# A change to a kernel

A Trainium2 kernel in Tile. Each change is traced through the code before it is run; then its result is given, and at the end why.

## The reference

~~~python
import numpy as np
import jax
import jax.numpy as jnp
def _softmax(x, axis=-1):
    return jax.nn.softmax(x, axis=axis)
def _gelu(x):
    return jax.nn.gelu(x, approximate=True)
def _silu(x):
    return jax.nn.silu(x)
def _sigmoid(x):
    return jax.nn.sigmoid(x)
def _layernorm(x, axis=-1, eps=1e-05):
    m = jnp.mean(x, axis=axis, keepdims=True)
    v = jnp.var(x, axis=axis, keepdims=True)
    return (x - m) / jnp.sqrt(v + eps)
def _scatter_add(tgt, idx, src, axis=0):
    return tgt.at[idx].add(src)
def _segment_sum(src, seg, n):
    return jax.ops.segment_sum(src, seg, n)
kernel_name = 'mk_recurrent_d1_jaxref_r2_63b9a3'
def setup_inputs(seed: int=0):
    np.random.seed(seed)
    _w = jnp.asarray
    def _L0_attn_setup():
        import jax, jax.numpy as jnp
        import numpy as np
        import math
        B, L, D, N = (8, 2048, 512, 16)
        key = jax.random.key(seed)
        k1, k2, k3, k4, k5, k6 = jax.random.split(key, 6)
        return {'x': jax.random.normal(k1, (B, L, D), dtype=jnp.float32), 'delta': jax.random.normal(k2, (D, N, 1), dtype=jnp.float32), 'alpha': jax.random.normal(k3, (D, N, 1), dtype=jnp.float32), 'beta': jax.random.normal(k4, (D, N, 1), dtype=jnp.float32), 'gamma': jax.random.normal(k5, (D, N), dtype=jnp.float32), 'omega': jax.random.normal(k6, (D,), dtype=jnp.float32)}
    _L0_attn_in = _L0_attn_setup()
    def _L0_ffn_setup():
        import jax, jax.numpy as jnp
        import numpy as np
        D_MODEL = 512
        NUM_EXPERTS = 8
        TOP_K = 2
        key = jax.random.key(seed)
        ks = jax.random.split(key, 5)
        scale = 1.0 / np.sqrt(D_MODEL)
        x = jax.random.normal(ks[0], (4, 1024, D_MODEL), dtype=jnp.float32)
        We = jax.random.uniform(ks[1], (NUM_EXPERTS, D_MODEL, D_MODEL), jnp.float32, -scale, scale)
        be = jax.random.uniform(ks[2], (NUM_EXPERTS, D_MODEL), jnp.float32, -scale, scale)
        Wg = jax.random.uniform(ks[3], (NUM_EXPERTS, D_MODEL), jnp.float32, -scale, scale)
        bg = jax.random.uniform(ks[4], (NUM_EXPERTS,), jnp.float32, -scale, scale)
        return {'x': x, 'We': We, 'be': be, 'Wg': Wg, 'bg': bg}
    _L0_ffn_in = _L0_ffn_setup()
    _d = {'L0_attn_x': _L0_attn_in['x'], 'L0_attn_delta': _L0_attn_in['delta'], 'L0_attn_alpha': _L0_attn_in['alpha'], 'L0_attn_beta': _L0_attn_in['beta'], 'L0_attn_gamma': _L0_attn_in['gamma'], 'L0_attn_omega': _L0_attn_in['omega'], 'L0_ffn_We': _L0_ffn_in['We'], 'L0_ffn_be': _L0_ffn_in['be'], 'L0_ffn_Wg': _L0_ffn_in['Wg'], 'L0_ffn_bg': _L0_ffn_in['bg']}
    _x0 = _d['L0_attn_x']
    _d['L0_attn_x'] = jax.random.normal(jax.random.fold_in(jax.random.key(seed), 1), (2, 4096, 512), dtype=_x0.dtype)
    del _x0
    return _d
def reference(L0_attn_x, L0_attn_delta, L0_attn_alpha, L0_attn_beta, L0_attn_gamma, L0_attn_omega, L0_ffn_We, L0_ffn_be, L0_ffn_Wg, L0_ffn_bg):
    def _L0_attn_ref(x, delta, alpha, beta, gamma, omega):
        import jax, jax.numpy as jnp
        import numpy as np
        import math
        B, L, D, N = (8, 2048, 512, 16)
        b, l, d = x.shape
        n_state = gamma.shape[-1]
        scale = math.sqrt(1.0 / n_state)
        residual = x * omega
        xt = jnp.swapaxes(x, -1, -2)
        p = jax.nn.sigmoid(delta)
        a = jax.nn.sigmoid(alpha)
        q = 1.0 - p * a
        t = jnp.arange(l, dtype=x.dtype)
        vander = t[None, None, :] * jnp.log(q)
        kernel = p * beta * jnp.exp(vander)
        k = jnp.einsum('dnl,dn->dl', kernel, gamma * scale)
        n_fft = 2 * l
        k_f = jnp.fft.rfft(k, n=n_fft)
        x_f = jnp.fft.rfft(xt, n=n_fft)
        out = jnp.fft.irfft(x_f * k_f, n=n_fft)[..., :l]
        return jnp.swapaxes(out, -1, -2) + residual
    def _L0_ffn_ref(x, We, be, Wg, bg):
        import jax, jax.numpy as jnp
        import numpy as np
        D_MODEL = 512
        NUM_EXPERTS = 8
        TOP_K = 2
        B, S, D = x.shape
        xf = x.reshape(-1, D)
        gate_logits = xf @ Wg.T + bg
        topk_vals, topk_idx = jax.lax.top_k(gate_logits, TOP_K)
        gate_w = jax.nn.softmax(topk_vals, axis=-1)
        all_out = jnp.einsum('nd,ehd->neh', xf, We) + be
        sel = jnp.take_along_axis(all_out, topk_idx[:, :, None], axis=1)
        out = jnp.sum(sel * gate_w[:, :, None], axis=1)
        return out.reshape(B, S, D)
    x = L0_attn_x
    xn = _layernorm(x, axis=-1)
    s = _L0_attn_ref(xn, L0_attn_delta, L0_attn_alpha, L0_attn_beta, L0_attn_gamma, L0_attn_omega)
    g = _silu(_L0_ffn_ref(xn, L0_ffn_We, L0_ffn_be, L0_ffn_Wg, L0_ffn_bg))
    x = x + s * g
    return x
_drawn_inputs = setup_inputs
def setup_inputs(seed=0):
    import zlib
    import numpy as np
    out = dict(_drawn_inputs(seed))
    spreads = {}
    factors = {'L0_ffn_be': 4.592}
    for name, (base, spread) in spreads.items():
        noise = np.random.default_rng([zlib.crc32(name.encode()), seed]).standard_normal(out[name].shape)
        drawn = base * np.exp(spread * noise) if base else spread * noise
        out[name] = jnp.asarray(drawn.astype(out[name].dtype))
    for name, factor in factors.items():
        out[name] = (out[name] * factor).astype(out[name].dtype)
    return out
~~~

## The kernel

This version passes the check below. Lines that stand in the diff are not repeated here, as marked.

~~~python
from contextlib import ExitStack
import concourse.bass as bass
import concourse.tile as tile
from concourse import mybir
# ... lines 5 to 15 stand in the diff
    tc: tile.TileContext,
    x: bass.AP,
    x_rev: bass.AP,
    params: bass.AP,
    omega: bass.AP,
    w_e: bass.AP,
    b_e: bass.AP,
    w_g: bass.AP,
    b_g: bass.AP,
    out: bass.AP,
# ... lines 26 to 78 stand in the diff
            nc.vector.tensor_mul(q, pa[:, 0, :], pa[:, 1, :])
            nc.vector.tensor_scalar(q, q, -1.0, 1.0, ALU.mult, ALU.add)
            nc.scalar.activation(lnq, q, AF.Ln)
            nc.vector.tensor_mul(coef, pa[:, 0, :], par[:, 2, :])
            nc.vector.scalar_tensor_tensor(
                coef, par[:, 3, :], float(N) ** -0.5, coef, ALU.mult, ALU.mult
            )
            kp = su.tile([P, KD, 2 * P], FP)
            nc.gpsimd.memset(kp, 0.0)
            for dt in range(KD):
                k = kp[:, dt, P - 1 : 2 * P - 1]
                for n in range(N):
                    i = G + dt * N + n
                    e = su2.tile([P, P], FP)
                    nc.scalar.activation(e, steps[:, 0:P], AF.Exp, scale=lnq[:, i : i + 1])
                    nc.vector.scalar_tensor_tensor(
                        k, e, coef[:, i : i + 1], k, ALU.mult, ALU.add
                    )
                nc.vector.tensor_add(k[:, 0:1], k[:, 0:1], om[:, dt : dt + 1])
            nc.sync.dma_start(out=k_dram.rearrange("(dt p) m -> p dt m", p=P), in_=kp)
            own = su.tile([P, GD], FP)
            nc.gpsimd.memset(own, 1.0)
            nc.gpsimd.affine_select(
                out=own, in_=own, compare_op=ALU.is_ge, fill=0.0,
                base=0, pattern=[[-N, GD]], channel_multiplier=1,
            )
            nc.gpsimd.affine_select(
                out=own, in_=own, compare_op=ALU.is_ge, fill=0.0,
                base=N - 1, pattern=[[N, GD]], channel_multiplier=-1,
            )
            nc.vector.tensor_mul(
                coef_m,
# ... lines 111 to 153 stand in the diff
            nc.gpsimd.memset(a[:, :, :, 0:1], 0.0)
# ... lines 155 to 161 stand in the diff
                in_=bass.AP(src.tensor, src.offset, [[1, P], [2 * P, GD], [1, P]]),
            )
            powers = small.tile([P, P + 1], FP)
            nc.scalar.activation(powers, steps, AF.Exp, scale=lnq[:, g : g + 1])
            pw = ps_w.tile([P, P], FP)
            nc.tensor.transpose(pw, powers[:, 0:P], ident)
            w = work.tile([P, P], FP)
            nc.vector.tensor_copy(w, pw)
# ... lines 170 to 176 stand in the diff
                add[:, :, :, 1:CB],
# ... lines 178 to 184 stand in the diff
            s = work.tile([P, GD * C], FP)
            nc.vector.tensor_tensor_scan(
# ... lines 187 to 302 stand in the diff
):
    import numpy as np
    import concourse.bacc as bacc
    from concourse.bass_utils import run_bass_kernel_spmd
    x = np.asarray(L0_attn_x)
    B, L, D = x.shape
    N = np.asarray(L0_attn_gamma).shape[-1]
    NE = np.asarray(L0_ffn_We).shape[0]
    C, KD = B * L // P, D // P
    def two_layouts(a):
        a = np.asarray(a).reshape(D, N)
# ... lines 314 to 330 stand in the diff
    arrays = {f"in_{k}": np.ascontiguousarray(a) for k, a in arrays.items()}
    nc = bacc.Bacc("TRN2", target_bir_lowering=False, num_devices=1)
    args = [
# ... lines 334 to 340 stand in the diff
    return r.results[0]["out_0"].reshape(B, L, D)
~~~

## The check

Each version is built for the chip and then run in the instruction-level simulator with its race detector on. The run must end, and the outputs must be finite and agree with the reference within bounds. A version can fail by a data race, a semaphore race, a deadlock, NaN or inf, wrong values, a read of memory that it has not written, or a refusal by the build. The simulator fills memory that was never written with NaN and refuses most reads of bytes that still belong to an earlier tile. Tile gives a tile its slot at its first write; tiles of one tag take their slots in the order in which the code first writes them, while other ready work may be reordered; a deadlock over slots is found when the kernel is built. The race detector takes semaphore waits and drains, with what follows from them, as order. Queue order serves between TensorE's matmuls and transposes, except in the row-tile case below; on another engine it does not order a compute instruction's write after an earlier compute instruction's read, whatever the distance. It also counts as data races, when nothing orders them, two engines on one PSUM bank and 32-partition quadrant, reads included; two matmuls from different row tiles of one tiling mode into one bank and quadrant; and two Pool instructions in which different Q7 cores both read or both write the same 16 partitions, the cores being counted from each operand's start partition. A wait on an engine's compute instruction covers its earlier compute instructions. Most reads of SBUF or PSUM bytes last written under another tensor's name are refused, padding included.

## Change 1, to the kernel above

~~~diff
--- before.py
+++ after.py
@@ -5,11 +5,16 @@
 from concourse.masks import make_identity
 from concourse._compat import with_exitstack
 FP = mybir.dt.float32
+BF = mybir.dt.bfloat16
 U32 = mybir.dt.uint32
+I32 = mybir.dt.int32
 AF = mybir.ActivationFunctionType
 ALU = mybir.AluOpType
+AX = mybir.AxisListType
 P = 128
 EPS = 1e-5
+SX = 8
+NOWHERE = float(1 << 20)
 @with_exitstack
 def tile_ssm_then_moe(
     ctx: ExitStack,
@@ -26,53 +31,65 @@
     n_batch: int,
 ):
     nc = tc.nc
-    C, _, D = x.shape
+    C, _, D = x_rev.shape
+    T = C * P
     NE = w_e.shape[0]
     KD = D // P
     N = params.shape[2] * P // (2 * D)
     GD = P // N
     G = D // GD
     CB = C // n_batch
-    HALF = NE // 2
+    NT = C + NE - 1
+    QD = D // 4
+    GQ = QD // GD
     PSUM = bass.MemoryType.PSUM
     const = ctx.enter_context(tc.tile_pool(name="const", bufs=1))
-    psum_stats = ctx.enter_context(tc.tile_pool(name="psum_stats", bufs=1, space=PSUM))
     dram = ctx.enter_context(tc.tile_pool(name="dram", bufs=1, space=bass.MemoryType.DRAM))
-    xs = const.tile([P, D, C], FP)
-    w_lo = const.tile([P, HALF, KD, D], FP)
+    k_dram = dram.tile([D, 2 * P], FP)
+    s_dram = dram.tile([T, D + SX], FP)
+    y_dram = dram.tile([NT * P, D], FP)
     ident = const.tile([P, P], FP)
-    be_sb = const.tile([NE, D], FP)
-    wg_sb = const.tile([P, KD, NE], FP)
-    gate_c = const.tile([P, 2, NE], FP)
-    mean_rstd = psum_stats.tile([P, 2, C], FP)
-    k_dram = dram.tile([D, 2 * P], FP)
+    x_idx = [const.tile([P, NT], U32, name=f"x_idx{r}") for r in range(2)]
+    y_idx = const.tile([P, NT], U32)
+    o_idx = const.tile([P, NT], U32)
+    e_idx = [const.tile([P, NT], I32, name=f"e_idx{r}") for r in range(2)]
     make_identity(nc, ident)
-    nc.gpsimd.iota(
-        gate_c[:, 1, :], pattern=[[1, NE]], base=0, channel_multiplier=0,
-        allow_small_or_imprecise_dtypes=True,
-    )
+    def bc(ap, *shape):
+        return ap.to_broadcast(list(shape))
     with ExitStack() as ab:
         abc = ab.enter_context(tc.tile_pool(name="ab_const", bufs=1))
-        ld = ab.enter_context(tc.tile_pool(name="ab_load", bufs=4))
-        small = ab.enter_context(tc.tile_pool(name="ab_small", bufs=3))
+        ps_l = ab.enter_context(tc.tile_pool(name="ps_l", bufs=1, space=PSUM))
+        quarters = ab.enter_context(tc.tile_pool(name="quarters", bufs=5))
+        xs = [quarters.tile([P, QD, C], FP, tag="q", name=f"xs{i}") for i in range(4)]
         steps = abc.tile([P, P + 1], FP)
         carry = abc.tile([P, GD * n_batch, CB], FP)
-        flip = abc.tile([P, P], FP)
         eps = abc.tile([P, 1], FP)
         lnq = abc.tile([P, 2 * G], FP)
         coef = abc.tile([P, 2 * G], FP)
         coef_m = abc.tile([P, G, GD], FP)
-        stats = abc.tile([P, 2, C], FP)
+        stats = abc.tile([P, C, 4], FP)
+        wg_sb = abc.tile([P, KD, NE], FP)
+        gate_b = abc.tile([P, NE], FP)
+        flip = abc.tile([P, P], FP)
+        lg = ps_l.tile([P, C, NE], FP)
         nc.gpsimd.iota(
             steps, pattern=[[1, P + 1]], base=0, channel_multiplier=0,
             allow_small_or_imprecise_dtypes=True,
         )
         nc.gpsimd.memset(eps, EPS)
-        with tc.tile_pool(name="setup", bufs=1) as su, tc.tile_pool(name="setup2", bufs=3) as su2:
+        with ExitStack() as ph0:
+            su = ph0.enter_context(tc.tile_pool(name="setup", bufs=1))
+            su2 = ph0.enter_context(tc.tile_pool(name="setup2", bufs=2))
+            ld = ph0.enter_context(tc.tile_pool(name="x_load", bufs=2))
+            small = ph0.enter_context(tc.tile_pool(name="small", bufs=2))
+            xtp = ph0.enter_context(tc.tile_pool(name="xnT", bufs=2))
+            ps_t = ph0.enter_context(tc.tile_pool(name="ps_t", bufs=3, space=PSUM))
             par = su.tile([P, 4, 2 * G], FP)
             om = su.tile([P, KD], FP)
             nc.sync.dma_start(out=par, in_=params)
             nc.sync.dma_start(out=om, in_=omega)
+            nc.sync.dma_start(out=wg_sb, in_=w_g)
+            nc.sync.dma_start(out=gate_b, in_=b_g.to_broadcast([P, NE]))
             pa = su.tile([P, 2, 2 * G], FP)
             q = su.tile([P, 2 * G], FP)
             nc.scalar.activation(pa, par[:, 0:2, :], AF.Sigmoid)
@@ -111,43 +128,196 @@
                 own.unsqueeze(1).to_broadcast([P, G, GD]),
                 coef[:, 0:G].unsqueeze(2).to_broadcast([P, G, GD]),
             )
-        nc.gpsimd.memset(carry, 1.0)
-        nc.gpsimd.memset(carry[:, :, 0:1], 0.0)
-        nc.gpsimd.memset(flip, 0.0)
+            nc.gpsimd.memset(carry, 1.0)
+            nc.gpsimd.memset(carry[:, :, 0:1], 0.0)
+            nc.gpsimd.memset(flip, 0.0)
+            nc.gpsimd.affine_select(
+                out=flip, in_=flip, compare_op=ALU.not_equal, fill=1.0,
+                base=1 - P, pattern=[[1, P]], channel_multiplier=1,
+            )
+            LC = 4
+            for c in range(0, C, LC):
+                xt = ld.tile([P, LC, D], FP, tag="ld")
+                nc.sync.dma_start(out=xt, in_=x_rev[c : c + LC].rearrange("c p d -> p c d"))
+                st = small.tile([P, LC, 6], FP)
+                mv = small.tile([P, LC, 2], FP)
+                for i in range(LC):
+                    nc.vector.bn_stats(st[:, i, :], xt[:, i, :])
+                    nc.vector.bn_aggr(mv[:, i, :], st[:, i, :])
+                rstd = stats[:, c : c + LC, 3]
+                nc.vector.tensor_copy(stats[:, c : c + LC, 2], mv[:, :, 0])
+                nc.scalar.activation(rstd, mv[:, :, 1], AF.Sqrt, bias=eps)
+                nc.vector.reciprocal(rstd, rstd)
+                for i in range(LC):
+                    nc.vector.tensor_scalar(
+                        xt[:, i, :], xt[:, i, :], stats[:, c + i, 2:3], stats[:, c + i, 3:4],
+                        ALU.subtract, ALU.mult,
+                    )
+                    for qi in range(4):
+                        nc.gpsimd.tensor_copy(
+                            xs[qi][:, :, c + i], xt[:, i, qi * QD : (qi + 1) * QD]
+                        )
+                    pt = ps_t.tile([P, KD, P], FP)
+                    for k in range(KD):
+                        nc.tensor.transpose(pt[:, k, :], xt[:, i, k * P : (k + 1) * P], ident)
+                    xnT = xtp.tile([P, KD, P], FP)
+                    nc.scalar.copy(xnT, pt)
+                    for k in range(KD):
+                        nc.tensor.matmul(
+                            lg[:, c + i, :], xnT[:, k, :], wg_sb[:, k, :],
+                            start=k == 0, stop=k == KD - 1,
+                        )
+        rt = ab.enter_context(tc.tile_pool(name="route", bufs=1))
+        rt2 = ab.enter_context(tc.tile_pool(name="route2", bufs=2))
+        def rtile(name, shape=None, dt=FP):
+            return rt.tile(shape or [P, C, NE], dt, name=name)
+        iota_e = rtile("iota_e", [P, NE])
+        iota_s = rtile("iota_s", [P, P], BF)
+        iota_f = rtile("iota_f", [P, P])
+        mask = rtile("mask", [P, NE, C])
+        tri = rtile("tri", [P, P])
+        ones = rtile("ones", [P, P])
+        back = rtile("back", [P, 1])
+        nc.gpsimd.iota(
+            iota_e, pattern=[[1, NE]], base=-NE, channel_multiplier=0,
+            allow_small_or_imprecise_dtypes=True,
+        )
+        nc.gpsimd.iota(
+            iota_f, pattern=[[1, P]], base=0, channel_multiplier=0,
+            allow_small_or_imprecise_dtypes=True,
+        )
+        nc.gpsimd.tensor_copy(iota_s, iota_f)
+        nc.gpsimd.iota(
+            back, pattern=[[1, 1]], base=P - 1, channel_multiplier=-1,
+            allow_small_or_imprecise_dtypes=True,
+        )
+        nc.gpsimd.memset(mask, 1.0)
+        nc.gpsimd.memset(mask[:, :, 0:1], 0.0)
+        nc.gpsimd.memset(ones, 1.0)
+        nc.gpsimd.memset(tri, 1.0)
         nc.gpsimd.affine_select(
-            out=flip, in_=flip, compare_op=ALU.not_equal, fill=1.0,
-            base=1 - P, pattern=[[1, P]], channel_multiplier=1,
+            out=tri, in_=tri, compare_op=ALU.is_gt, fill=0.0,
+            base=0, pattern=[[1, P]], channel_multiplier=-1,
         )
-        LC = 2
-        for c in range(0, C, LC):
-            xt = ld.tile([P, LC, D], FP, tag="ld")
-            nc.sync.dma_start(out=xt, in_=x_rev[c : c + LC].rearrange("c p d -> p c d"))
-            st = small.tile([P, LC, 6], FP)
-            mv = small.tile([P, LC, 2], FP)
-            for i in range(LC):
-                nc.vector.bn_stats(st[:, i, :], xt[:, i, :])
-                nc.vector.bn_aggr(mv[:, i, :], st[:, i, :])
-            rstd = stats[:, 1, c : c + LC]
-            nc.vector.tensor_copy(stats[:, 0, c : c + LC], mv[:, :, 0])
-            nc.scalar.activation(rstd, mv[:, :, 1], AF.Sqrt, bias=eps)
-            nc.vector.reciprocal(rstd, rstd)
-            for i in range(LC):
+        logits = rtile("logits")
+        ohs = [rtile("oh0"), rtile("oh1")]
+        tmp = rtile("tmp")
+        tmp2 = logits
+        tops = [rtile("top0", [P, C]), rtile("top1", [P, C])]
+        first = rtile("first", [P, C])
+        lo = [rtile(f"lo{r}", [P, C]) for r in range(2)]
+        hi = [rtile(f"hi{r}", [P, C]) for r in range(2)]
+        i32 = rtile("i32", [P, 2, C], I32)
+        te = rtile("te", [P, 5, NE])
+        te_i = rtile("te_i", [P, NE], I32)
+        ef = rtile("ef", [P, 2, NT])
+        ts = rtile("ts", [P, 4, NT])
+        def top2():
+            nc.vector.tensor_add(logits, lg, bc(gate_b.unsqueeze(1), P, C, NE))
+            for r in range(2):
+                top, oh = tops[r], ohs[r]
+                nc.vector.tensor_reduce(top, logits, AX.X, ALU.max)
+                nc.vector.tensor_tensor(
+                    oh, logits, bc(top.unsqueeze(2), P, C, NE), ALU.is_equal
+                )
+                nc.vector.scalar_tensor_tensor(
+                    tmp, oh, -float(NE), bc(iota_e.unsqueeze(1), P, C, NE), ALU.mult, ALU.add
+                )
+                nc.vector.tensor_reduce(first, tmp, AX.X, ALU.min)
+                nc.vector.tensor_scalar(first, first, float(NE), None, ALU.add)
+                nc.vector.tensor_tensor(
+                    oh, bc(iota_e.unsqueeze(1), P, C, NE), bc(first.unsqueeze(2), P, C, NE),
+                    ALU.is_equal,
+                )
+                if r == 0:
+                    nc.vector.scalar_tensor_tensor(
+                        logits, oh, -3.0e38, logits, ALU.mult, ALU.add
+                    )
+            nc.vector.tensor_sub(first, tops[0], tops[1])
+            nc.scalar.activation(stats[:, :, 0], first, AF.Sigmoid)
+            nc.scalar.activation(stats[:, :, 1], first, AF.Sigmoid, scale=-1.0)
+        def positions(r, ps_r):
+            oh = ohs[r]
+            flat = oh.rearrange("p c e -> p (c e)")
+            pre = ps_r.tile([P, C, NE], FP, tag="rt", name=f"pre{r}")
+            tot = ps_r.tile([P, C, NE], FP, tag="tot", name=f"tot{r}")
+            nc.tensor.matmul(tot.rearrange("p c e -> p (c e)"), ones, flat, start=True, stop=True)
+            nc.tensor.matmul(pre.rearrange("p c e -> p (c e)"), tri, flat, start=True, stop=True)
+            by_e = tmp.rearrange("p c e -> p (c e)").rearrange("p (e c) -> p e c", e=NE)
+            upto = tmp2.rearrange("p c e -> p (c e)").rearrange("p (e c) -> p e c", e=NE)
+            nc.vector.tensor_copy(by_e, tot.rearrange("p c e -> p e c"))
+            nc.vector.tensor_tensor_scan(
+                upto.rearrange("p e c -> p (e c)"), mask.rearrange("p e c -> p (e c)"),
+                by_e.rearrange("p e c -> p (e c)"), 0.0, ALU.mult, ALU.add,
+            )
+            n_t, ends, starts, one = (te[:, i, :] for i in range(4))
+            nc.vector.tensor_scalar(te_i, upto[:, :, C - 1], float(P - 1), None, ALU.add)
+            nc.vector.tensor_scalar(te_i, te_i, 7, None, ALU.arith_shift_right)
+            nc.vector.tensor_copy(n_t, te_i)
+            nc.vector.memset(one, 1.0)
+            nc.vector.tensor_tensor_scan(ends, one, n_t, 0.0, ALU.mult, ALU.add)
+            nc.vector.tensor_sub(starts, ends, n_t)
+            nc.vector.tensor_scalar(starts, starts, float(P), None, ALU.mult)
+            nc.vector.memset(ef[:, 0, :], 0.0)
+            for e in range(NE - 1):
+                nc.vector.scalar_tensor_tensor(
+                    ef[:, 0, :], iota_f[:, 0:NT], ends[:, e : e + 1], ef[:, 0, :],
+                    ALU.is_ge, ALU.add,
+                )
+            nc.vector.tensor_copy(e_idx[r], ef[:, 0, :])
+            nc.vector.tensor_sub(upto, upto, by_e)
+            nc.vector.tensor_add(upto, upto, bc(starts.unsqueeze(2), P, NE, C))
+            nc.vector.tensor_add(tmp, pre, upto.rearrange("p e c -> p c e"))
+            nc.vector.tensor_mul(tmp, tmp, oh)
+            nc.vector.tensor_reduce(first, tmp, AX.X, ALU.add)
+            nc.vector.tensor_copy(i32[:, 0, :], first)
+            nc.vector.tensor_scalar(i32[:, 1, :], i32[:, 0, :], 127, None, ALU.bitwise_and)
+            nc.vector.tensor_copy(lo[r], i32[:, 1, :])
+            nc.vector.tensor_scalar(i32[:, 1, :], i32[:, 0, :], 7, None, ALU.arith_shift_right)
+            nc.vector.tensor_copy(hi[r], i32[:, 1, :])
+        def table_step(r, c, tab):
+            at = rt2.tile([P, P], BF, tag="at")
+            nc.vector.tensor_scalar(at, iota_s, lo[r][:, c : c + 1], None, ALU.is_equal)
+            nf = 2 if r == 0 else 4
+            val = rt2.tile([P, 4, NT], BF, tag="val")
+            vals = [float(c + 1), back, hi[0][:, c : c + 1], lo[0][:, c : c + 1]]
+            for f in range(nf):
                 nc.vector.tensor_scalar(
-                    xs[:, :, c + i], xt[:, i, :], stats[:, 0, c + i : c + i + 1],
-                    stats[:, 1, c + i : c + i + 1], ALU.subtract, ALU.mult,
-                )
-        nc.tensor.matmul(
-            mean_rstd.rearrange("p s c -> p (s c)"), flip, stats.rearrange("p s c -> p (s c)"),
-            start=True, stop=True,
-        )
-        nc.sync.dma_start(out=be_sb, in_=b_e)
-        nc.sync.dma_start(out=wg_sb, in_=w_g)
-        nc.sync.dma_start(out=gate_c[:, 0, :], in_=b_g.to_broadcast([P, NE]))
+                    val[:, f, :], iota_s[:, 0:NT], hi[r][:, c : c + 1], vals[f],
+                    ALU.is_equal, ALU.mult,
+                )
+            nc.tensor.matmul(
+                tab[:, 0:nf, :].rearrange("p f j -> p (f j)"), at,
+                val[:, 0:nf, :].rearrange("p f j -> p (f j)"), start=c == 0, stop=c == C - 1,
+            )
+        def table_end(r, tab):
+            nf = 2 if r == 0 else 4
+            nc.vector.tensor_copy(ts[:, 0:nf, :], tab[:, 0:nf, :])
+            row, none = ef[:, 0, :], ef[:, 1, :]
+            nc.vector.scalar_tensor_tensor(
+                row, ts[:, 0, :], float(P), ts[:, 1, :], ALU.mult, ALU.add
+            )
+            nc.vector.tensor_scalar(
+                x_idx[r], row, float(-P), 0.0, ALU.add, ALU.max
+            )
+            if r == 1:
+                nc.vector.scalar_tensor_tensor(
+                    y_idx, ts[:, 2, :], float(P), ts[:, 3, :], ALU.mult, ALU.add
+                )
+                nc.vector.tensor_scalar(
+                    none, ts[:, 0, :], 0.0, NOWHERE + P, ALU.is_equal, ALU.mult
+                )
+                nc.vector.scalar_tensor_tensor(
+                    o_idx, row, float(-P), none, ALU.add, ALU.add
+                )
+        ldk = ab.enter_context(tc.tile_pool(name="toep", bufs=2))
+        small = ab.enter_context(tc.tile_pool(name="ab_small", bufs=2))
         state = ab.enter_context(tc.tile_pool(name="state", bufs=1))
         work = ab.enter_context(tc.tile_pool(name="ab_work", bufs=2))
-        ps_w = ab.enter_context(tc.tile_pool(name="ps_w", bufs=2, space=PSUM))
+        ps_w = ab.enter_context(tc.tile_pool(name="ps_w", bufs=1, space=PSUM))
         ps_h = ab.enter_context(tc.tile_pool(name="ps_h", bufs=2, space=PSUM))
         ps_y = ab.enter_context(tc.tile_pool(name="ps_y", bufs=2, space=PSUM))
+        ps_r = ab.enter_context(tc.tile_pool(name="ps_r", bufs=1, space=PSUM))
         adds = []
         for i in range(2):
             a = state.tile([P, GD, n_batch, CB], FP, name=f"add{i}")
@@ -155,7 +325,8 @@
             adds.append(a)
         def states(g):
             chans = slice(g * GD, (g + 1) * GD)
-            toep = ld.tile([P, GD, P], FP, tag="ld")
+            here = slice(g % GQ * GD, (g % GQ + 1) * GD)
+            toep = ldk.tile([P, GD, P], FP, tag="toep")
             src = k_dram[chans, 0:P]
             nc.sync.dma_start(
                 out=toep,
@@ -170,7 +341,7 @@
             ph = ps_h.tile([P, GD, n_batch, CB], FP)
             nc.tensor.matmul(
                 ph.rearrange("p d b c -> p (d b c)"), w,
-                xs[:, chans, :].rearrange("p d c -> p (d c)"), start=True, stop=True,
+                xs[g // GQ][:, here, :].rearrange("p d c -> p (d c)"), start=True, stop=True,
             )
             add = adds[g % 2]
             nc.vector.tensor_mul(
@@ -178,7 +349,7 @@
                 ph[:, :, :, 0 : CB - 1],
                 coef_m[:, g, :].unsqueeze(2).unsqueeze(3).to_broadcast([P, GD, n_batch, CB - 1]),
             )
-            decay = work.tile([P, GD * C], FP)
+            decay = work.tile([P, GD * C], FP, bufs=1)
             nc.scalar.activation(
                 decay, carry.rearrange("p s c -> p (s c)"), AF.Copy, scale=powers[:, P : P + 1]
             )
@@ -187,116 +358,178 @@
                 s, decay, add.rearrange("p d b c -> p (d b c)"), 0.0, ALU.mult, ALU.add
             )
             return toep, powers, s
-        def outputs(g, toep, powers, s):
+        def outputs(g, sq, toep, powers, s):
             py = ps_y.tile([P, GD, C], FP)
             nc.tensor.matmul(
                 py.rearrange("p d c -> p (d c)"), powers[:, 1 : P + 1], s, start=True, stop=False
             )
+            at = g % GQ * GD
             for i in range(GD):
                 nc.tensor.matmul(
-                    py[:, i, :], toep[:, i, :], xs[:, g * GD + i, :], start=False, stop=i == GD - 1
-                )
-            nc.scalar.copy(xs[:, g * GD : (g + 1) * GD, :], py)
+                    py[:, i, :], toep[:, i, :], xs[g // GQ][:, at + i, :],
+                    start=False, stop=i == GD - 1,
+                )
+            nc.scalar.copy(sq[:, :, at : at + GD].rearrange("p c d -> p d c"), py)
+        def keep_stats():
+            ps = ps_r.tile([P, C, 4], FP, tag="rt", name="ps_stats")
+            nc.tensor.matmul(
+                ps.rearrange("p c v -> p (c v)"), flip, stats.rearrange("p c v -> p (c v)"),
+                start=True, stop=True,
+            )
+            sf = tmp.rearrange("p c e -> p (c e)")[:, 0 : 4 * C].rearrange("p (c v) -> p c v", v=4)
+            nc.vector.tensor_copy(sf, ps)
+            nc.sync.dma_start(
+                out=s_dram[:, D : D + 4].rearrange("(c p) v -> p c v", p=P), in_=sf
+            )
+        todo = []
+        tabs = {}
+        def open_table(r):
+            tabs[r] = ps_r.tile([P, 4, NT], FP, tag="tot", name=f"tab{r}")
+        todo.append([top2])
+        todo.append([lambda: positions(0, ps_r)])
+        todo.append([keep_stats])
+        todo.append([lambda: open_table(0)])
+        for c in range(0, C, 4):
+            todo.append([lambda c=c, i=i: table_step(0, c + i, tabs[0]) for i in range(4)])
+        todo.append([lambda: table_end(0, tabs[0])])
+        todo.append([lambda: positions(1, ps_r)])
+        todo.append([lambda: open_table(1)])
+        for c in range(0, C, 4):
+            todo.append([lambda c=c, i=i: table_step(1, c + i, tabs[1]) for i in range(4)])
+        todo.append([lambda: table_end(1, tabs[1])])
         held = states(0)
+        sq = None
         for g in range(G):
+            if g % GQ == 0:
+                sq = quarters.tile([P, C, QD], FP, tag="q", name=f"sq{g // GQ}")
             ahead = states(g + 1) if g + 1 < G else None
-            outputs(g, *held)
+            if todo:
+                for f in todo.pop(0):
+                    f()
+            outputs(g, sq, *held)
             held = ahead
-            if g >= G // 2 and g % 8 == 0:
-                e = (g - G // 2) // 8
-                nc.sync.dma_start(out=w_lo[:, e], in_=w_e[e].rearrange("(k p) h -> p k h", p=P))
+            if g % GQ == GQ - 1:
+                qi = g // GQ
+                nc.sync.dma_start(
+                    out=s_dram[:, qi * QD : (qi + 1) * QD].rearrange("(c p) d -> p c d", p=P),
+                    in_=sq,
+                )
+        while todo:
+            for f in todo.pop(0):
+                f()
     with ExitStack() as cc:
-        wpool = cc.enter_context(tc.tile_pool(name="w_hi", bufs=1))
-        cp = cc.enter_context(tc.tile_pool(name="c_pool", bufs=2))
-        c1 = cc.enter_context(tc.tile_pool(name="c_one", bufs=1))
+        wp = cc.enter_context(tc.tile_pool(name="w", bufs=1, reuse_waits="tile"))
+        gp = cc.enter_context(tc.tile_pool(name="gathered", bufs=3, reuse_waits="tile"))
+        xp = cc.enter_context(tc.tile_pool(name="xnT", bufs=2, reuse_waits="tile"))
+        yp = cc.enter_context(tc.tile_pool(name="y", bufs=3, reuse_waits="tile"))
+        sp = cc.enter_context(tc.tile_pool(name="sm", bufs=4, reuse_waits="tile"))
+        ps_t = cc.enter_context(tc.tile_pool(name="ps_t2", bufs=2, space=PSUM))
         ps_e = cc.enter_context(tc.tile_pool(name="ps_e", bufs=4, space=PSUM))
-        ps_t = cc.enter_context(tc.tile_pool(name="ps_t", bufs=1, space=PSUM))
-        ps_g = cc.enter_context(tc.tile_pool(name="ps_g", bufs=1, space=PSUM))
-        ps_s = cc.enter_context(tc.tile_pool(name="ps_s", bufs=1, space=PSUM))
-        w_hi = wpool.tile([P, NE - HALF, KD, D], FP)
-        for e in range(HALF, NE):
-            nc.sync.dma_start(
-                out=w_hi[:, e - HALF], in_=w_e[e].rearrange("(k p) h -> p k h", p=P)
-            )
-        def load(c):
-            xt = cp.tile([P, D], FP, tag="x")
-            nc.sync.dma_start(out=xt, in_=x[c])
-            return xt
-        def prepare(c, xt):
-            acc = cp.tile([P, D], FP, tag="acc")
-            nc.vector.tensor_scalar(
-                acc, xt, mean_rstd[:, 0, c : c + 1], mean_rstd[:, 1, c : c + 1],
-                ALU.subtract, ALU.mult,
-            )
+        w_sb = wp.tile([P, NE, KD, D], FP)
+        be_sb = wp.tile([P, NE, D], FP)
+        eps2 = wp.tile([P, 1], FP)
+        nc.vector.memset(eps2, EPS)
+        nc.sync.dma_start(out=be_sb, in_=b_e.to_broadcast([P, NE, D]))
+        for e in range(NE):
+            nc.sync.dma_start(out=w_sb[:, e], in_=w_e[e].rearrange("(k p) h -> p k h", p=P))
+        def gather(to, of, idx):
+            nc.gpsimd.indirect_dma_start(
+                out=to, out_offset=None, in_=of,
+                in_offset=bass.IndirectOffsetOnAxis(ap=idx, axis=0),
+            )
+        held_e = {}
+        def experts_of(r, j, engine):
+            n = 4
+            key = (r, j // n, engine)
+            if key not in held_e:
+                j0 = j // n * n
+                j1 = min(j0 + n, NT)
+                _, held_e[key] = nc.values_load_multi_w_load_instructions(
+                    e_idx[r][0:1, j0:j1], engines=[engine], min_val=0, max_val=NE - 1,
+                    skip_runtime_bounds_check_because="a count of NE - 1 comparisons",
+                )
+            return held_e[key][j % n]
+        def fetch(r, j):
+            xg = gp.tile([P, D], FP, tag="xg")
+            gather(xg, x, x_idx[r][:, j : j + 1])
+            if r == 0:
+                return (xg,)
+            sg = gp.tile([P, D + SX], FP, tag="sg")
+            gather(sg, s_dram[:, :], x_idx[r][:, j : j + 1])
+            yg = gp.tile([P, D], FP, tag="yg")
+            gather(yg, y_dram[:, :], y_idx[:, j : j + 1])
+            return xg, sg, yg
+        def prepare(r, j, got):
+            xg = got[0]
+            if r == 0:
+                sm = sp.tile([P, 12], FP, tag="sm")
+                nc.vector.bn_stats(sm[:, 0:6], xg)
+                nc.vector.bn_aggr(sm[:, 6:8], sm[:, 0:6])
+                nc.scalar.activation(sm[:, 8:9], sm[:, 7:8], AF.Sqrt, bias=eps2)
+                nc.vector.reciprocal(sm[:, 8:9], sm[:, 8:9])
+                mean, rstd = sm[:, 6:7], sm[:, 8:9]
+            else:
+                mean, rstd = got[1][:, D + 2 : D + 3], got[1][:, D + 3 : D + 4]
+            xn = xp.tile([P, D], FP, tag="xn")
+            nc.vector.tensor_scalar(xn, xg, mean, rstd, ALU.subtract, ALU.mult)
             pt = ps_t.tile([P, KD, P], FP)
             for k in range(KD):
-                nc.tensor.transpose(pt[:, k, :], acc[:, k * P : (k + 1) * P], ident)
-            xnT = cp.tile([P, KD, P], FP)
+                nc.tensor.transpose(pt[:, k, :], xn[:, k * P : (k + 1) * P], ident)
+            xnT = xp.tile([P, KD, P], FP, tag="xnT")
             nc.scalar.copy(xnT, pt)
-            pg = ps_g.tile([P, P], FP, tag="pg")
+            return xnT
+        def expert(r, j, xnT):
+            e = experts_of(r, j, mybir.EngineType.PE)
+            pe = ps_e.tile([P, D], FP, tag="pe")
             for k in range(KD):
                 nc.tensor.matmul(
-                    pg[:, 0:NE], xnT[:, k, :], wg_sb[:, k, :], start=k == 0, stop=k == KD - 1
-                )
-            sm = cp.tile([P, 8, 8], FP, tag="sm")
-            logits, top, best, diff, pick1, pick2 = (sm[:, i, :] for i in range(6))
-            idx = sm[:, 6, :].bitcast(U32)
-            wts = sm[:, 7, :]
-            nc.vector.tensor_add(logits, pg[:, 0:NE], gate_c[:, 0, :])
-            nc.vector.max(top, logits)
-            nc.vector.max_index(idx, top, logits)
-            nc.vector.tensor_copy(best[:, 0:2], idx[:, 0:2])
-            nc.vector.tensor_sub(diff[:, 0:1], top[:, 0:1], top[:, 1:2])
-            nc.scalar.activation(diff[:, 1:2], diff[:, 0:1], AF.Sigmoid)
-            nc.scalar.activation(diff[:, 2:3], diff[:, 0:1], AF.Sigmoid, scale=-1.0)
-            nc.vector.tensor_scalar(
-                pick1, gate_c[:, 1, :], best[:, 0:1], diff[:, 1:2], ALU.is_equal, ALU.mult
-            )
-            nc.vector.tensor_scalar(
-                pick2, gate_c[:, 1, :], best[:, 1:2], diff[:, 2:3], ALU.is_equal, ALU.mult
-            )
-            nc.vector.tensor_add(wts, pick1, pick2)
-            return xt, acc, xnT, wts
-        def expert(e, xnT):
-            we = w_lo[:, e] if e < HALF else w_hi[:, e - HALF]
-            pe = ps_e.tile([P, D], FP, tag="pe")
-            for k in range(KD):
-                nc.tensor.matmul(pe, xnT[:, k, :], we[:, k, :], start=k == 0, stop=k == KD - 1)
+                    pe, xnT[:, k, :], w_sb[:, bass.ds(e, 1), k, :].rearrange("p e d -> p (e d)"),
+                    start=k == 0, stop=k == KD - 1,
+                )
             return pe
-        def bias(wts):
-            pg = ps_g.tile([P, P], FP, tag="pg")
-            nc.tensor.transpose(pg[0:NE, :], wts, ident)
-            wT = c1.tile([NE, P], FP)
-            nc.scalar.copy(wT, pg[0:NE, :])
-            pe = ps_e.tile([P, D], FP, tag="pe")
-            nc.tensor.matmul(pe, wT, be_sb, start=True, stop=True)
-            return pe
-        xt = load(0)
-        ready = prepare(0, xt)
-        xt = load(1)
-        for c in range(C):
-            x_c, acc, xnT, wts = ready
-            for e in range(NE):
-                pe = expert(e, xnT)
-                if e == 0:
-                    nc.scalar.activation(acc, pe, AF.Copy, scale=wts[:, 0:1])
-                else:
-                    nc.vector.scalar_tensor_tensor(
-                        acc, pe, wts[:, e : e + 1], acc, ALU.mult, ALU.add
-                    )
-                if e == 3:
-                    pb = bias(wts)
-                    nc.vector.tensor_add(acc, acc, pb)
-                if e == 5 and c + 1 < C:
-                    ready = prepare(c + 1, xt)
-            sig = ps_s.tile([P, D], FP)
-            nc.scalar.activation(sig, acc, AF.Sigmoid)
-            nc.vector.tensor_mul(acc, acc, sig)
-            nc.vector.tensor_mul(acc, acc, xs[:, :, c])
-            nc.vector.tensor_add(acc, acc, x_c)
-            nc.sync.dma_start(out=out[c], in_=acc)
-            if c + 2 < C:
-                xt = load(c + 2)
+        def finish(r, j, got, pe):
+            e = experts_of(r, j, mybir.EngineType.DVE)
+            be = be_sb[:, bass.ds(e, 1), :].rearrange("p e d -> p (e d)")
+            if r == 0:
+                y = yp.tile([P, D], FP, tag="y")
+                nc.vector.tensor_add(y, pe, be)
+                nc.sync.dma_start(out=y_dram[j * P : (j + 1) * P, :], in_=y)
+                return
+            xg, sg, yg = got
+            w1, w2 = sg[:, D : D + 1], sg[:, D + 1 : D + 2]
+            y = yp.tile([P, D], FP, tag="y")
+            nc.scalar.activation(y, yg, AF.Copy, scale=w1)
+            nc.vector.scalar_tensor_tensor(y, be, w2, y, ALU.mult, ALU.add)
+            nc.vector.scalar_tensor_tensor(y, pe, w2, y, ALU.mult, ALU.add)
+            g = yp.tile([P, D], FP, tag="g")
+            nc.scalar.activation(g, y, AF.Silu)
+            nc.vector.tensor_mul(g, g, sg[:, 0:D])
+            o = yp.tile([P, D], FP, tag="o")
+            nc.vector.tensor_add(o, g, xg)
+            put = nc.gpsimd.indirect_dma_start(
+                out=out, out_offset=bass.IndirectOffsetOnAxis(ap=o_idx[:, j : j + 1], axis=0),
+                in_=o, in_offset=None, bounds_check=T - 1, oob_is_err=False,
+            )
+            for before in puts:
+                tc.declare_no_dep(
+                    put.ins, before.ins, reason="each token has one slot: other rows"
+                )
+            puts.append(put)
+        puts = []
+        work_list = [(r, j) for r in range(2) for j in range(NT)]
+        AHEAD = 2
+        fetched = {}
+        ready = {}
+        for i in range(AHEAD):
+            fetched[i] = fetch(*work_list[i])
+        ready[0] = prepare(*work_list[0], fetched[0])
+        for i, (r, j) in enumerate(work_list):
+            if i + AHEAD < len(work_list):
+                fetched[i + AHEAD] = fetch(*work_list[i + AHEAD])
+            if i + 1 < len(work_list):
+                ready[i + 1] = prepare(*work_list[i + 1], fetched[i + 1])
+            pe = expert(r, j, ready.pop(i))
+            finish(r, j, fetched.pop(i), pe)
 def kernel(
     L0_attn_x, L0_attn_delta, L0_attn_alpha, L0_attn_beta, L0_attn_gamma, L0_attn_omega,
     L0_ffn_We, L0_ffn_be, L0_ffn_Wg, L0_ffn_bg,
@@ -314,17 +547,16 @@
         by_state = a.reshape(D * N // P, P).T
         by_channel = a.reshape(KD, P, N).transpose(1, 0, 2).reshape(P, KD * N)
         return np.concatenate([by_state, by_channel], axis=1)
-    chunks = x.reshape(C, P, D)
     arrays = {
-        "x": chunks,
-        "x_rev": chunks[:, ::-1, :],
+        "x": x.reshape(C * P, D),
+        "x_rev": x.reshape(C, P, D)[:, ::-1, :],
         "params": np.stack(
             [two_layouts(a) for a in (L0_attn_delta, L0_attn_alpha, L0_attn_beta, L0_attn_gamma)],
             axis=1,
         ),
         "omega": np.asarray(L0_attn_omega).reshape(KD, P).T,
         "w_e": np.asarray(L0_ffn_We).transpose(0, 2, 1),
-        "b_e": np.asarray(L0_ffn_be),
+        "b_e": np.asarray(L0_ffn_be).reshape(1, NE, D),
         "w_g": np.asarray(L0_ffn_Wg).T.reshape(KD, P, NE).transpose(1, 0, 2),
         "b_g": np.asarray(L0_ffn_bg).reshape(1, NE),
     }
@@ -334,7 +566,7 @@
         nc.dram_tensor(k, a.shape, mybir.dt.from_np(a.dtype), kind="ExternalInput").ap()
         for k, a in arrays.items()
     ]
-    args.append(nc.dram_tensor("out_0", (C, P, D), FP, kind="ExternalOutput").ap())
+    args.append(nc.dram_tensor("out_0", (C * P, D), FP, kind="ExternalOutput").ap())
     with tile.TileContext(nc) as tc:
         tile_ssm_then_moe(tc, *args, n_batch=B)
     r = run_bass_kernel_spmd(nc, [arrays], core_ids=[0])
~~~

### Trace

1. The diff, in order.
   - Header: BF, I32, AX, `SX = 8`, `NOWHERE` = 2^20.
   - Sizes: B=2, L=4096, D=512 give C=64, T=8192, NE=8, KD=4, N=16, GD=8, G=64, CB=32, NT=71, QD=128, GQ=16.
   - DRAM tiles: `k_dram`, `s_dram` [8192, 520], `y_dram` [9088, 512]. Index tiles are in `const`; `xs` becomes four tiles of tag "q" with 5 slots.
   - Phase 0: the normalised x also goes through PE to `lg`, one bank.
   - Routing: `top2`, `positions`, `table_step`, `table_end`, interleaved with the 64 groups through `todo`.
   - States/outputs: `toep` in its own pool, `decay` with one slot, results into `sq` and then `s_dram`.
   - Phase cc: dense experts become gathers, one expert per tile by register, and a scatter to `out`.
   - Host: x and `out` become [8192, 512], `b_e` gets a leading 1.

2. SBUF, bytes per partition. `const`: 512 + 6·288 = 2240. `ab_const`: 544+2048+32+512+512+2048+1024+128+32+512 = 7392. `quarters`: 5·32768 = 163840. Base: 173472.
   Phase 0 adds 7744 (`setup`) + 1024 + 16384 + 256 + 4096 = 29504, total 202976.
   Later, `route` adds 32+256+512+2048+512+512+32+2048+4096+2048+512+256+512+512+512+160+32+576+1152 = 16320. The others: `route2` 1664, `toep` 8192, `ab_small` 1088, `state` 4096, `ab_work` 1024+2048+4096 = 7168. Sum 38528, total 212000.
   The Trainium skill's SBUF page gives 224 KiB less 16 KiB of descriptor scratch, 212992. There are under 1,000 bytes left: it fits, narrowly, and `decay` with `bufs=1` is what makes it fit.
   Phase cc is about 127 KB plus `const`.

3. PSUM banks. Phase 0: `lg` 1 + `ps_t` 3 = 4. Groups: `lg` 1, `ps_w` 1, `ps_h` 2, `ps_y` 2, `ps_r` 2 (tags "rt", "tot") = 8 exactly. Phase cc: 2+4 = 6. `mean_rstd` no longer holds a bank. Closed.

4. `lg` takes 64 groups in one bank, each with `start=k == 0`. Does a later start spoil an earlier group? Each group runs its four matmuls in a row, and a start clears bits and not data, as the Trainium skill's PSUM page states. Completed columns stay. Closed.
   `tab` accumulates over 64 chunks with `start=c == 0`, in the "tot" bank. That tag is first written in the order tot0, tab0, tot1, tab1, and `table_end(0)` comes before `positions(1)`. No other group opens in it.

5. Slots of tag "q": `xs0..3` take four and `sq0` the fifth. `sq1` is first written in `outputs(16)`. The last reads of `xs0` are in `outputs(15)`, earlier in the code, so its slot can free. `sq2` and `sq3` follow the same way after groups 31 and 47. `toep`, `powers` and `s` hold two live tiles each (held and ahead) in two slots. `states(g+1)` needs the slot of g−1, whose reader `outputs(g-1)` is already written. `decay` is dead after its scan. No cycle.

6. `top2`. `iota_e` is −8..−1. At a maximum `tmp` is e−16 (−16..−9), elsewhere e−8 (−8..−1), so the minimum is the first maximum; adding 8 gives e−8, which matches `iota_e`. Adding −3e38 stays finite. The weights are sigmoid(±diff), a softmax over two. `positions` then overwrites `logits` through `tmp2`; both ranks are already done. Closed.

7. `positions`. `tri` keeps i > p, so `pre` counts strictly earlier partitions. The scan, with mask 0 at c=0, restarts per expert. (count+127)>>7 gives tiles; `ends` and `starts` follow. The largest sum of ceilings is 64+7 = 71 = NT. `e_idx` counts seven comparisons, 0..7, matching `max_val=NE - 1`. All values stay below 2^24. Right.

8. Tables. `val` holds c+1 ≤ 64, `back` ≤ 127, hi ≤ 70, lo ≤ 127: exact in bf16. Both pointer scalars are fp32, as the shared dtype requires. Token: (c+1)·128 + 127−p − 128, undoing `x_rev`. An empty slot gives row 0, `x_idx` 0 and `o_idx` = −128+2^20+128, beyond `T - 1` and dropped. `val[:, 2:4]` and `ts[:, 2:4]` are unread for r=0. Closed.

9. `keep_stats` flips all four columns with `flip`, so `s_dram` rows are in token order, matching `sq`. It writes `s_dram[:, D : D + 4]`.
   But `sg` is `[P, D + SX]` and `gather(sg, s_dram[:, :], ...)` copies 520 columns. Who writes 516..519? No printed line does. Does it fail? Those four columns land as NaN in `sg[:, 516:520]`. Engine reads of `sg` are `0:D`, D, D+1, D+2 and D+3; none touches the padding. The refusal stated is for bytes of another tensor or tile; these belong to `s_dram`'s own fresh DRAM. Whether a copy of unwritten bytes alone counts as a failing read is not settled by the code. This stays open as the main risk.

10. Lookahead across ranks. At i=69, `fetch(1, 0)` gathers `y_dram` before `finish(0, 69)` and `finish(0, 70)` are written; at i=70 `fetch(1, 1)` precedes `finish(0, 70)`. Can those rows be needed? A row in tile 69 needs at least 70 used tiles, that is, total rounding of 6 or 7 tiles over eight experts. That rounding averages about 4 with a spread near 0.8, so roughly a 1% case. Empty slots gather row 0. The later writes wait on the gather through the tile dependency, so no race. A small risk of F or E remains.

11. Phase cc slots. `xg`, `sg` and `yg` have three slots, with i, i+1 and i+2 live; `fetch(i+2)` needs that of i−1, finished earlier. In rank 1 the code writes put(i−1) before that fetch, and put(i−1) depends on nothing behind it. `xn` and `xnT` have two, `y`, `g`, `o` three. No cycle.

12. Operands. The expert index is loaded on PE for `w_sb` and on DVE for `be_sb`, each on its own engine. GpSimd touches only SBUF and DRAM. VectorE instructions have at most one tensor from PSUM (`pe`, `pre` or `lg`, for example). `Silu` is listed among the ScalarE functions.

13. Scatters. `declare_no_dep` removes order between the `put`s. Each token has one slot in rank 1, and empty slots are dropped by `bounds_check`, so rows are distinct. The Trainium skill requires unique indices only within one DMA; across them the rows are disjoint too. No race if rows are compared; a detector taking the whole of `out` would be another matter.

14. Weighing. Arithmetic, slots, banks and space all close. The riskiest new access is the gather of the `s_dram` padding (step 9), harmless to values because every use of `sg` stops at `D + 4`. If the copy itself is refused, the failure would be G. Next come the unordered scatters (B) and the early `y_dram` gather. A pass is the more likely result, with real doubt.

Verdict before the run: it passes the check (chance of passing: 60 in 100).

### Result

The version produced NaN or inf.

~~~text
NonfiniteError: s_dram_61 has 512 nan elements, 0.7692307692307693% of the runs that the gather moves
~~~

## Trying a fix

Step 9 found it: `sg` gathers columns 516..519 of `s_dram`, which nothing writes. 128 rows times 4 are the 512 NaN elements, and 4/520 is 0.769%. `SX = 4` sizes the row to its statistics. Step 10's early `y_dram` gather is mended too.

~~~diff
--- before.py
+++ after.py
@@ -14,5 +14,5 @@
 P = 128
 EPS = 1e-5
-SX = 8
+SX = 4
 NOWHERE = float(1 << 20)
 @with_exitstack
@@ -457,7 +457,9 @@
             sg = gp.tile([P, D + SX], FP, tag="sg")
             gather(sg, s_dram[:, :], x_idx[r][:, j : j + 1])
+            return xg, sg
+        def fetch_y(j):
             yg = gp.tile([P, D], FP, tag="yg")
             gather(yg, y_dram[:, :], y_idx[:, j : j + 1])
-            return xg, sg, yg
+            return yg
         def prepare(r, j, got):
             xg = got[0]
@@ -531,4 +533,6 @@
             pe = expert(r, j, ready.pop(i))
             finish(r, j, fetched.pop(i), pe)
+            if i + 1 < len(work_list) and work_list[i + 1][0] == 1:
+                fetched[i + 1] = (*fetched[i + 1], fetch_y(work_list[i + 1][1]))
 def kernel(
     L0_attn_x, L0_attn_delta, L0_attn_alpha, L0_attn_beta, L0_attn_gamma, L0_attn_omega,
~~~

All 516 columns are now written: 512 by `sq`, four by `keep_stats`. `fetch_y` first runs after `finish(0, 70)`, so all 71 tiles of `y_dram` precede its gathers. In code order one `yg` tile is live at a time, with three slots, and `sg` shrinks. What remains is what the first fault may have hidden: the unordered scatters, the offset made from `NOWHERE`, and the register-indexed expert reads. None is shown wrong by the code, so a pass is likelier than not. Chance of passing: 75 in 100.

The patched version passed the check.

The pass confirms that the unwritten padding was the fault shown; the patched version was not run on a chip. `SX = 4` removes those bytes, so the gather of `s_dram` moves only written elements. Moving `fetch_y` behind `finish` closes the early `y_dram` gather by the code, but no run tested that hunk alone. It gives up the two steps of `yg` lookahead: the gather for a tile now stands after `finish` of the tile before it, where it stood ahead of the two preceding `finish` calls.

## Why change 1 failed

The rule that decides comes from the check, which fails a read of memory that the version has not written. A gather is itself such a read: it is judged by the elements it moves, whether or not anything uses them later. Before the change there was no `s_dram`, no gather and no padding; the second half read `xs` and `mean_rstd` on chip.

On a chip this fault harms no value: every printed use of `sg` stops at `D + 4`, so the stale padding is moved and never consumed. Only the checker objects.

The trace in hindsight. Step 9 found the place but asked "Whether a copy of unwritten bytes alone counts as a failing read" and left that open. Step 14 then leaned on "every use of `sg` stops at `D + 4`". The check as stated already fails a read of unwritten memory and fills such memory with NaN, and `gather` moves whole rows, so the failure is certain on any routing. Step 14 also named G for the refusal; it came as NaN.

Step 10's second fault is real by the code: `fetch(1, 0)` gathers `y_dram` before `finish(0, 69)` and `finish(0, 70)` store their rows. Its 1% is low for tile 69 being used at all: with uniform remainders, 6 or 7 tiles of rounding have odds of 121 in 5040, about 2.4%. A fault also needs an early gather to pick such a row. The patched version lacks this fault, because `fetch_y` first runs after `finish(0, 70)`. No run shows whether it would have struck here.

To carry over. When a change pads a DRAM scratch row and gathers whole rows from it, compare the columns written with the columns the gather moves; under this check unwritten padding fails even if no later instruction reads it.
